# A change to a kernel

A Trainium2 kernel in raw Bass for eight cores. Each change is traced through the code before it is run; then its result is given, and at the end why.

## The inputs

The reference program's inputs, by name, type and shape, before any split over the cores:

~~~text
x: float32 [8, 256, 128]
ctx_512: float32 [8, 1601, 64]
L0_xattn_Wq: float32 [128, 128]
L0_xattn_bq: float32 [128]
L0_xattn_Wk: float32 [64, 128]
L0_xattn_bk: float32 [128]
L0_xattn_Wv: float32 [64, 128]
L0_xattn_bv: float32 [128]
L0_xattn_Wo: float32 [128, 128]
L0_xattn_bo: float32 [128]
L0_ffn_gamma1: float32 [128]
L0_ffn_Wq: float32 [128, 128]
L0_ffn_bq: float32 [128]
L0_ffn_Wdown: float32 [128, 64]
L0_ffn_bdown: float32 [64]
L0_ffn_Wup: float32 [64, 256]
L0_ffn_bup: float32 [256]
L0_ffn_Wo: float32 [128, 128]
L0_ffn_bo: float32 [128]
L0_ffn_gamma2: float32 [128]
L0_ffn_Wg: float32 [128, 8]
L0_ffn_bg: float32 [8]
L0_ffn_We: float32 [8, 128, 128]
L1_xattn_Wq: float32 [128, 1024]
L1_xattn_Wk: float32 [64, 1024]
L1_xattn_Wv: float32 [64, 1024]
L1_xattn_Wo: float32 [1024, 128]
L1_xattn_bo: float32 [128]
L1_ffn_w1: float32 [512, 128]
L1_ffn_conv_w: float32 [512, 1, 3]
L1_ffn_conv_b: float32 [512]
L1_ffn_w2: float32 [128, 512]
L2_xattn_Wq: float32 [128, 128]
L2_xattn_bq: float32 [128]
L2_xattn_Wk: float32 [64, 128]
L2_xattn_bk: float32 [128]
L2_xattn_Wv: float32 [64, 128]
L2_xattn_bv: float32 [128]
L2_ffn_macro_w: float32 [128, 4]
L2_ffn_micro_w: float32 [4, 128, 2]
L2_ffn_gate_w: float32 [8, 128, 256]
L2_ffn_up_w: float32 [8, 128, 256]
L2_ffn_down_w: float32 [8, 256, 128]
L3_xattn_Wq: float32 [128, 128]
L3_xattn_Wkv: float32 [256, 64]
L3_xattn_Wo: float32 [128, 128]
L3_ffn_gate_w: float32 [32, 128]
L3_ffn_gate_bias: float32 [32]
L3_ffn_w_gate: float32 [32, 64, 128]
L3_ffn_w_up: float32 [32, 64, 128]
L3_ffn_w_down: float32 [32, 128, 64]
L3_ffn_sh_gate: float32 [128, 128]
L3_ffn_sh_up: float32 [128, 128]
L3_ffn_sh_down: float32 [128, 128]
~~~

## The kernel

This version passes the check below. Parts that the changes do not touch are left out, as marked.

~~~python
import math
from contextlib import ExitStack
import concourse.bass as bass
from concourse import mybir
F32 = mybir.dt.float32
F16 = mybir.dt.float16
BF16 = mybir.dt.bfloat16
ALU = mybir.AluOpType
ACT = mybir.ActivationFunctionType
AX = mybir.AxisListType
P = 128
CORES = 8
B, S, D, DC, LK = 1, 256, 128, 64, 1601
NT = B * S // P
QT = S // P
KT = -(-LK // P)
LAST = LK - (KT - 1) * P
PIECES = [(0, 401), (401, 400), (801, 400), (1201, 400)]
NP_ = len(PIECES)
CB = DC + 2
LN_EPS = 1e-5
def rows(t):
    return P if t < KT - 1 else LAST
class Plan:
    def __init__(self, timed, incs, credits):
        self.steps = [op for _, op in sorted(timed, key=lambda x: x[0])]
        count = dict(credits)
        for op in self.steps:
            for n, k in incs[op["kind"]].items():
                count[n] += k
            op["count"] = dict(count)
    def run(self, emit):
        for op in self.steps:
            emit(op)
def at(op, name, less=0):
    return op["count"][name] - less
def semaphores(nc, stack, name):
    taken = []
    def clear():
        first = last = None
# ... lines 41 to 44 left out
        for first, last in runs.items():
            nc.gpsimd.sem_clear(range(first, last + 1))
        nc.all_engine_barrier()
    def sem(n):
        handle = stack.enter_context(nc.semaphore(f"{name}_{n}"))
        taken.append(handle)
        return handle
# ... lines 52 to 57 left out
        self.arrived = stack.enter_context(nc.semaphore(f"{name}_weights"))
# ... lines 59 to 65 left out
        self.all = 16 * len(self.loads)
    def tiles(self, *names):
        return [self.tile[n] for n in names]
    def load(self, sp):
        for dst, src in self.loads:
            sp.dma_start(dst, src).then_inc(self.arrived, 16)
class ContextSplit:
    def __init__(self, nc, g, stack, sem, name):
        sb = lambda n, s, d: stack.enter_context(nc.sbuf_tensor(f"{name}_{n}", s, d))
# ... lines 75 to 77 left out
    def load(self, sp):
        for half in range(2):
            sp.dma_start(self.stage[half * DC:(half + 1) * DC, :], self.g.ctxT_dram).then_inc(self.landed, 16)
# ... lines 81 to 90 left out
def layer_norm(nc, g, name, ahead, context=False):
    with ExitStack() as c:
        sem = semaphores(nc, c, name)
        sb = lambda n, s, d=F32: c.enter_context(nc.sbuf_tensor(f"{name}_{n}", s, d))
        stats = sb("stats", [P, NT, 6])
        xn = sb("xn", [P, NT, D])
        ps = c.enter_context(nc.psum_tensor(f"{name}_ps", [P, 512], F32))
        stats_done, moments_done, std_done = sem("stats_done"), sem("moments_done"), sem("std_done")
        rstd_done, xn_done, turned, xnT_done = sem("rstd_done"), sem("xn_done"), sem("turned"), sem("xnT_done")
        ctx = ContextSplit(nc, g, c, sem, name) if context else None
        block = c.enter_context(nc.Block())
        @block.sync
        def _(sp):
            if ctx:
                ctx.load(sp)
            if ahead:
                ahead.load(sp)
        @block.vector
        def _(dve):
            for t in range(NT):
                nc.vector.bn_stats(stats[:, t, :], g.x[:, t, :]).then_inc(stats_done, 1)
            for t in range(NT):
                dve.wait_ge(stats_done, t + 1)
                nc.vector.bn_aggr(g.mv[:, t, :], stats[:, t, :]).then_inc(moments_done, 1)
            dve.wait_ge(std_done, 1)
            nc.vector.reciprocal(g.rstd[:, :], g.std[:, :]).then_inc(rstd_done, 1)
            dve.wait_ge(rstd_done, 1)
            for t in range(NT):
                nc.vector.tensor_scalar(xn[:, t, :], g.x[:, t, :], g.mv[:, t, 0:1], g.rstd[:, t:t + 1], ALU.subtract, ALU.mult).then_inc(xn_done, 1)
            if ctx:
                ctx.splits(dve)
        if ctx:
            @block.gpsimd
            def _(pool):
                ctx.ones_row(pool)
        @block.scalar
        def _(act):
            act.wait_ge(moments_done, NT)
            nc.scalar.activation(g.std[:, :], g.mv[:, :, 1], ACT.Sqrt, bias=g.cols[:, 0:1]).then_inc(std_done, 1)
            act.wait_ge(turned, NT)
            nc.scalar.activation(g.xnT[:, 0, :], ps[:, 0:S], ACT.Copy).then_inc(xnT_done, 1)
            if ctx:
                ctx.casts(act)
        @block.tensor
        def _(pe):
            for t in range(NT):
                pe.wait_ge(xn_done, t + 1)
                nc.tensor.transpose(ps[:, t * P:(t + 1) * P], xn[:, t, :], g.ident[:, :]).then_inc(turned, 1)
# ... lines 139 to 145 left out
        self.jobs, self.taken = [], []
# ... lines 147 to 152 left out
        self.arrived = [sem(f"e_arrived{k}") for k in range(2)]
        self.rounded, self.low = sem("e_rounded"), sem("e_low")
    def load(self, sp):
        for m, (_, src) in enumerate(self.matrices):
            if m >= 2:
                sp.wait_ge(self.low, self.taken[m - 2])
            sp.dma_start(self.raw[m % 2][0:src.shape[0], 0:src.shape[1], :], src).then_inc(self.arrived[m % 2], 16)
    def round(self, act, job):
        m, n, c, parts = self.jobs[job]
        act.wait_ge(self.arrived[m % 2], m // 2 * 16 + 16)
        scale = WEIGHT_SCALE if len(parts) == 2 else 1.0
        self.nc.scalar.activation(parts[0][0:n, c, :], self.raw[m % 2][0:n, c, :], ACT.Copy, scale=scale).then_inc(self.rounded, 1)
    def rest(self, dve, job):
        m, n, c, parts = self.jobs[job]
        dve.wait_ge(self.rounded, job + 1)
        if len(parts) == 2:
            self.nc.vector.scalar_tensor_tensor(parts[1][:, c, :], self.raw[m % 2][:, c, :], WEIGHT_SCALE, parts[0][:, c, :],
                                                ALU.mult, ALU.subtract).then_inc(self.low, 1)
        else:
            dve.sem_inc(self.low, 1)
def small_attention(nc, g, name, w, ahead, scale, has_bo, context=False):
    H, DH, HG, W = 16, 8, 4, 32
    G = H // HG
    MROW, SUM = 24, 8
    with ExitStack() as c:
        sem = semaphores(nc, c, name)
        sb = lambda n, s, d=F32: c.enter_context(nc.sbuf_tensor(f"{name}_{n}", s, d))
        pb = lambda n, s: c.enter_context(nc.psum_tensor(f"{name}_{n}", s, F32))
        wq, wo, bq, bo = w.tiles("wq", "wo", "bq", "bo")
# ... lines 182 to 185 left out
        ctx_a, ctx_b = g.ctx_a, g.ctx_b
# ... lines 187 to 193 left out
        mx = sb("mx", [P, QT, HG, NP_])
        negm = sb("negm", [P, QT, HG, W], F16)
        prob = sb("prob", [P, 4, HG * S])
        acc = sb("acc", [P, G, S])
        rec, on, onT = sb("rec", [P, QT, H]), sb("on", [P, QT, D]), sb("onT", [P, S])
        warm = sb("warm", [P, 1])
        layer_norm(nc, g, name + "n", ahead, context)
        ps_s, ps_m = [pb(f"ps_s{i}", [P, 1024]) for i in range(2)], [pb(f"ps_m{i}", [P, 512]) for i in range(2)]
        ps_o, ps_w = pb("ps_o", [P, 512]), pb("ps_w", [P, 512])
        qk, ex, pv, mm, mr, nm = sem("scores"), sem("exped"), sem("pv"), sem("maxmm"), sem("maxed"), sem("negmax")
        mj, mf, kc, qs, qb = sem("side"), sem("side_free"), sem("k_split"), sem("q_split"), sem("q_blocks")
        ac, init, wsplit, rc = sem("acc_out"), sem("init"), sem("wsplit"), sem("recip")
        qc, hk = sem("q_out"), sem("k_high")
        pj, pf = sem("early"), sem("early_free")
        early_bank = lambda op: ps_s[op["bank"] // 2][:, op["bank"] % 2 * 512:op["bank"] % 2 * 512 + 512]
        LEAD = 5
        timed = [(-100, dict(kind="Q1", g=0)), (-99, dict(kind="Q1D", g=0))]
# ... lines 211 to 235 left out
        for _, op in timed:
            op["par"] = op.get("g", 0) % 2
        incs = {"S": dict(qk=1, ex=1), "PV": dict(pv=1), "M": dict(mm=1, mr=1), "MF": dict(nm=1), "K0": dict(mj=1, mf=1, hk=1),
                "K": dict(pj=1, pf=1), "KD": dict(kc=1), "V": dict(pj=1, pf=1), "Q1": dict(mj=1, mf=1), "Q2": dict(mj=1, mf=1),
                "Q1D": dict(qs=1, qb=1), "Q2D": dict(qs=1, qb=1), "N": dict(ac=1),
                "T": dict(mj=1, mf=1, rc=1), "W": dict(mj=1, mf=1), "O": dict(mj=1, mf=1)}
        plan = Plan(timed, incs, dict(qk=0, ex=2, pv=4, mm=0, mr=2, nm=0, mj=0, mf=1, kc=2, qs=1, qb=0, ac=0, rc=0, hk=0, pj=0, pf=4))
# ... lines 243 to 252 left out
        block = c.enter_context(nc.Block())
# ... lines 254 to 290 left out
                    nc.tensor.matmul(ps_m[op["count"]["mm"] % 2 ^ 1][:, 0:n], q_max[:, op["par"], op["j"], q * P:(q + 1) * P],
                                     k16[:, op["g"], k0:k0 + n], start=True, stop=True).then_inc(mm, 1)
# ... lines 293 to 434 left out
        def _(pool):
            def emit(op):
                k = op["kind"]
                if k == "KD":
                    pool.wait_ge(pf, at(op, "pf"))
                    (k0, n), h = PIECES[op["piece"]], op["piece"] % 2
                    nc.gpsimd.tensor_tensor(k16[:, op["g"], k0:k0 + n], kf[:, h, 0:n], kneg[:, h, 0:n], ALU.add).then_inc(kc, 1)
                elif k in ("Q1D", "Q2D") and (k, op["g"]) != ("Q1D", 0):
                    pool.wait_ge(mf, at(op, "mf"))
                    pool.wait_ge(qb, at(op, "qb", 1))
                    expand_queries(nc.gpsimd, op)
            plan.run(emit)
def wide_attention(nc, g, name, w, ahead, H, HG, DH, scale, combined, biased, experts=()):
    G = H // HG
    C1 = DC + 1
    N = HG * S
    PAIR = 2 // HG
    PB, SB, MB = 8, 3, 3
    POOLED = 9
    SV = KT - POOLED + 1
    total = B * G
    with ExitStack() as c:
        sem = semaphores(nc, c, name)
        sb = lambda n, s, d=F32: c.enter_context(nc.sbuf_tensor(f"{name}_{n}", s, d))
        pb = lambda n, s: c.enter_context(nc.psum_tensor(f"{name}_{n}", s, F32))
        wq, wk, wv, bo = w.tiles("wq", "wk", "wv", "bo")
        wo = w.tile["wo"] if combined else None
        bq = w.tile["bq"] if biased else None
        wqk = sb("wqk", [P, H, P])
        bqk = sb("bqk", [1, P]) if biased else None
        wvo = sb("wvo", [P, G, D])
        k_a, k_b, v = g.ctx_a, g.ctx_b, g.ctx_v
        q_a, q_b = sb("q_a", [P, 4, N], F16), sb("q_b", [C1, 4, N], F16)
        mx, negm = sb("mx", [P, QT, HG, NP_]), sb("negm", [P, QT, HG], F16)
        prob = sb("prob", [P, PB, N])
        sum_p, sum_v = sb("sum_p", [P, 2, N]), sb("sum_v", [P, 2, N])
        acc, rec, on = sb("acc", [P, S]), sb("rec", [P, S]), sb("on", [P, G, S])
        warm = sb("warm", [P, 1])
        split = ExpertSplit(nc, g, c, sem, name, experts) if experts else None
        layer_norm(nc, g, name + "n", ahead)
        ps_s, ps_m = [pb(f"ps_s{i}", [P, 512]) for i in range(SB)], [pb(f"ps_m{i}", [P, 512]) for i in range(MB)]
        ps_o, ps_w = pb("ps_o", [P, 512]), pb("ps_w", [P, 512])
        qk, ex, pv, mm, mr, nm = sem("scores"), sem("exped"), sem("pv"), sem("maxmm"), sem("maxed"), sem("negmax")
        mj, mf, qc = sem("side"), sem("side_free"), sem("q_cast")
        ac, od = sem("acc_out"), sem("normed")
        sp_, sv = sem("sum_pool"), sem("sum_vector")
        LEAD = 8
        timed = []
        for s in range(total):
            base = KT * s
            window = base - KT - LEAD
            f = dict(s=s, g=s % G, par=s % 2, par4=s % 4)
            q1, q2 = dict(kind="Q1", **f), dict(kind="Q2", **f)
            timed += [(window - 4.5, dict(kind="F", **f)), (window - 4, q1), (window - 3, dict(kind="Q1D", **f)), (base - LEAD - 0.1, dict(kind="MF", **f)), (base - LEAD + 0.2, q2)]
            pieces = [(j, q, k) for j in range(HG) for k in range(NP_) for q in range(QT)]
# ... lines 490 to 500 left out
        incs = {"S": dict(qk=1, ex=1), "PV": dict(pv=1), "M": dict(mm=1, mr=1), "MF": dict(nm=1),
                "Q1": dict(mj=1, mf=1, qc=1), "Q1D": {}, "Q2": dict(mj=1, mf=1), "A": dict(ac=1),
                "N": dict(mj=1, mf=1), "ND": dict(od=1), "C": {}, "O": dict(mj=1, mf=1), "OD": {}, "E": {}, "F": dict(mj=1, mf=1)}
        plan = Plan(timed, incs, dict(qk=0, ex=SB, pv=PB, mm=0, mr=MB, nm=0, mj=0, mf=1, qc=0, ac=0, od=1))
        block = c.enter_context(nc.Block())
        if experts:
            @block.sync
            def _(sp):
                split.load(sp)
        @block.tensor
        def _(pe):
            pe.sem_inc(pv, PB)
            pe.wait_ge(w.arrived, w.all)
            def emit(op):
                k = op["kind"]
                if k == "S":
# ... lines 517 to 520 left out
                    bank = ps_s[(op["count"]["qk"] - 1) % SB]
                    nc.tensor.matmul(bank[0:n, 0:N], k_a[:, t * P:t * P + n], q_a[:, op["par4"], :], start=True, stop=False)
                    nc.tensor.matmul(bank[0:n, 0:N], k_b[0:C1, t * P:t * P + n], q_b[:, op["par4"], :],
                                     start=False, stop=True).then_inc(qk, 1)
# ... lines 525 to 535 left out
                elif k == "M":
# ... lines 537 to 539 left out
                    k0, n = PIECES[op["piece"]]
                    q0 = op["j"] * S + op["q"] * P
                    r0 = DC * (op["q"] % 2)
                    nc.tensor.matmul(ps_m[(op["count"]["mm"] - 1) % MB][:, 0:n], q_a[r0:r0 + DC, op["par4"], q0:q0 + P],
                                     g.ctx_hi[r0:r0 + DC, k0:k0 + n], start=True, stop=True).then_inc(mm, 1)
                elif k in ("F", "Q1", "Q2", "N", "O"):
# ... lines 546 to 560 left out
                    elif k == "Q2":
                        pe.wait_ge(nm, at(op, "nm"))
                        for j in range(HG):
                            for q in range(QT):
                                c0 = j * S + q * P
# ... lines 566 to 570 left out
                            r = nc.tensor.matmul(ps_w[rows_ * j:rows_ * j + rows_, 0:S], g.ones[:, 0:rows_], sum_v[:, op["par"], j * S:(j + 1) * S],
                                                 start=True, stop=True)
# ... lines 573 to 582 left out
        def _(act):
# ... lines 584 to 588 left out
            def emit(op):
                k = op["kind"]
                if k == "S":
# ... lines 592 to 594 left out
                    st = op["s"]
# ... lines 596 to 603 left out
                elif k == "F":
# ... lines 605 to 611 left out
                    heads = slice(op["g"] * HG, (op["g"] + 1) * HG)
# ... lines 613 to 629 left out
        def _(dve):
# ... lines 631 to 634 left out
            def emit(op):
                k = op["kind"]
                if k == "PV" and op["t"] > POOLED:
# ... lines 638 to 640 left out
                    dst = sum_v[0:n, op["par"], :]
                    if t == POOLED + 1:
                        nc.vector.tensor_tensor(dst, prob[:, (m - 1) % PB, :], prob[:, m % PB, :], ALU.add).then_inc(sv, 2)
                    else:
                        dve.wait_ge(sv, op["s"] * SV + (t - POOLED + SV))
                        nc.vector.tensor_tensor(dst, dst, prob[0:n, m % PB, :], ALU.add).then_inc(sv, 1)
                elif k == "C":
                    dve.wait_ge(sp_, op["s"] * POOLED + 2 * POOLED)
                    dve.wait_ge(sv, op["s"] * SV + 2 * SV - 1)
                    dst = sum_v[:, op["par"], :]
                    nc.vector.tensor_tensor(dst, dst, sum_p[:, op["par"], :], ALU.add).then_inc(sv, 1)
                elif k == "M":
                    if op["first"] and op["count"]["nm"] > 0:
                        dve.wait_ge(nm, at(op, "nm"))
                    dve.wait_ge(mm, at(op, "mm"))
                    n = PIECES[op["piece"]][1]
                    nc.vector.reduce_max(mx[:, op["q"], op["j"], op["piece"]:op["piece"] + 1],
                                         ps_m[(op["count"]["mm"] - 1) % MB][:, 0:n], AX.X).then_inc(mr, 1)
                elif k == "E":
                    split.rest(dve, op["job"])
                elif k == "MF":
                    dve.wait_ge(mr, at(op, "mr"))
                    nc.vector.tensor_reduce(negm[:, :, :], mx[:, :, :, :], AX.X, ALU.max, negate=True).then_inc(nm, 1)
                elif k == "Q1D":
                    dve.wait_ge(qc, at(op, "qc"))
                    nc.vector.scalar_tensor_tensor(q_b[0:DC, op["par4"], :], q_a[0:DC, op["par4"], :], g.cols[0:DC, 5:6],
                                                   ps_w[0:DC, 0:N], ALU.mult, ALU.add).then_inc(mf, 1)
                elif k == "ND":
                    dve.wait_ge(mj, at(op, "mj"))
                    nc.vector.reciprocal(rec[:, :], ps_w[:, 0:S]).then_inc(mf, 1)
                    dve.wait_ge(mf, at(op, "mf"))
                    dve.wait_ge(ac, at(op, "ac"))
                    nc.vector.tensor_tensor(on[:, op["g"], :], acc[:, :], rec[:, :], ALU.mult).then_inc(od, 1)
                elif k == "OD":
                    dve.wait_ge(mj, at(op, "mj"))
                    xb = g.xb[:, 0, :]
                    nc.vector.tensor_tensor(xb, ps_w[:, 0:S], xb, ALU.add).then_inc(mf, 1)
            plan.run(emit)
        @block.gpsimd
        def _(pool):
            pool.sem_inc(sp_, POOLED)
            def emit(op):
                if op["kind"] == "PV" and 0 < op["t"] < POOLED:
                    m = op["count"]["pv"] - PB - 1
                    pool.wait_ge(ex, at(op, "pv", PB - SB))
                    dst = sum_p[:, op["par"], :]
                    if op["t"] == 1:
                        if op["s"] >= 2:
                            pool.wait_ge(sv, op["s"] * SV)
# ... lines 690 to 695 stand in the diff
    def __init__(self, n, nbuf, order):
        self.n, self.nbuf, self.order = n, nbuf, order
    def run(self, engine, emit):
        n, nb = self.n, self.nbuf
        for s in range(n + max(off for _, off in self.order)):
            for kind, off in self.order:
                if 0 <= s - off < n:
                    emit(kind, s - off, (s - off) % nb)
    def done(self, engine, sem, t):
        engine.wait_ge(sem, t + (1 + self.nbuf))
    def free(self, engine, sem, t):
        engine.wait_ge(sem, t + 1)
    def free1(self, engine, sem, t):
        engine.wait_ge(sem, t + self.nbuf)
def moments(nc, g, name, ahead, rms=False):
    with ExitStack() as c:
        sem = semaphores(nc, c, name)
        stats = c.enter_context(nc.sbuf_tensor(f"{name}_stats", [P, NT, 6], F32))
        sq = c.enter_context(nc.sbuf_tensor(f"{name}_sq", [P, NT, 2], F32))
        stats_done, moments_done, std_done, rstd_done = sem("stats_done"), sem("moments_done"), sem("std_done"), sem("rstd_done")
        with nc.Block() as block:
            @block.sync
            def _(sp):
                ahead.load(sp)
            @block.vector
            def _(dve):
                for t in range(NT):
                    nc.vector.bn_stats(stats[:, t, :], g.x[:, t, :]).then_inc(stats_done, 1)
                for t in range(NT):
                    dve.wait_ge(stats_done, t + 1)
                    nc.vector.bn_aggr(g.mv[:, t, :], stats[:, t, :]).then_inc(moments_done, 1)
                dve.wait_ge(std_done, 1)
                nc.vector.reciprocal(g.rstd[:, :], g.std[:, :]).then_inc(rstd_done, 1)
                if rms:
                    dve.wait_ge(rstd_done, 1)
                    nc.vector.tensor_tensor(sq[:, :, 0], g.rstd[:, :], g.rstd[:, :], ALU.mult).then_inc(rstd_done, 1)
                    dve.wait_ge(rstd_done, 2)
                    nc.vector.tensor_tensor(sq[:, :, 1], sq[:, :, 0], g.mv[:, :, 1], ALU.mult).then_inc(rstd_done, 1)
                    dve.wait_ge(std_done, 2)
                    nc.vector.reciprocal(g.rrms[:, :], g.rms[:, :]).then_inc(rstd_done, 1)
            @block.scalar
            def _(act):
                act.wait_ge(moments_done, NT)
                nc.scalar.activation(g.std[:, :], g.mv[:, :, 1], ACT.Sqrt, bias=g.cols[:, 0:1]).then_inc(std_done, 1)
                if rms:
                    act.wait_ge(rstd_done, 3)
                    nc.scalar.activation(g.rms[:, :], sq[:, :, 1], ACT.Sqrt, bias=g.cols[:, 6:7]).then_inc(std_done, 1)
def head_mix_ffn(nc, g, name, w, ahead):
    H, DH, E = 16, 8, 8
    C3 = 3 * D
    with ExitStack() as c:
        sem = semaphores(nc, c, name)
        sb = lambda n, s, d=F32: c.enter_context(nc.sbuf_tensor(f"{name}_{n}", s, d))
        pb = lambda n, s, d=F32: c.enter_context(nc.psum_tensor(f"{name}_{n}", s, d))
# ... lines 750 to 752 left out
        with ExitStack() as c1:
            sb1 = lambda n, s, d=F32: c1.enter_context(nc.sbuf_tensor(f"{name}_{n}", s, d))
            pb1 = lambda n, s, d=F32: c1.enter_context(nc.psum_tensor(f"{name}_{n}", s, d))
            wqkv, wdT, wup, wo, bdown, brow, bo, gamma = w.tiles("wq", "wdT", "wup", "wo", "bdown", "brow", "bo", "gamma1")
            bdb, bias = sb1("bdb", [DC, P]), sb1("bias", [P, C3])
# ... lines 758 to 765 left out
            folded, ready, biased = sem("folded"), sem("ready"), sem("biased")
# ... lines 767 to 770 left out
            MULTIPLIED, POOLED = 9, 10
# ... lines 772 to 785 left out
            def _(pe):
# ... lines 787 to 794 left out
                def emit(kind, t, b):
# ... lines 796 to 814 left out
            def _(act):
# ... lines 816 to 818 left out
                def emit(kind, t, b):
# ... lines 820 to 837 left out
            def _(pool):
                pool.sem_inc(s["prod"], NB)
                pool.sem_inc(s["weigh"], NB)
                def emit(kind, t, b):
                    if kind == "prod":
                        done(pool, s["qkv"], t)
                        free(pool, s["att"], t)
                        nc.gpsimd.tensor_tensor(*products(b, 0, MULTIPLIED), ALU.mult).then_inc(s[kind], 1)
                    elif kind == "weigh":
                        done(pool, s["exp"], t)
                        free(pool, s["mix"], t + 2)
                        nc.gpsimd.tensor_tensor(*weighted(b, 0, POOLED), ALU.mult).then_inc(s[kind], 1)
                flow.run(pool, emit)
            @block.vector
            def _(dve):
# ... lines 853 to 860 left out
                def emit(kind, t, b):
# ... lines 862 to 909 left out
        with ExitStack() as c1:
            sb1 = lambda n, s, d=F32: c1.enter_context(nc.sbuf_tensor(f"{name}b_{n}", s, d))
# ... lines 912 to 931 left out
                def emit(kind, t, b):
                    if kind == "turn":
                        free1(pe, s["zT"], t)
                        nc.tensor.transpose(ps_t[:, 0:P], z2[:, t, :], g.ident[:, :]).then_inc(s[kind], 1)
                    elif kind == "mm":
                        done(pe, s["zT"], t)
                        free1(pe, s["logit"], t)
                        free(pe, s["scale"], t + 2)
                        nc.tensor.matmul(ps_g[:, 0:E], zT[:, b, :], wg[:, :], start=True, stop=True)
                        for k in range(2):
                            r = nc.tensor.matmul(ps_e[b % 2][:, k * 512:(k + 1) * 512], zT[:, b, :], we[:, k * 512:(k + 1) * 512], start=True, stop=True)
                        r.then_inc(s[kind], 1)
# ... lines 944 to 1000 left out
WEIGHT_SCALE = 128.0
# ... lines 1002 to 1007 left out
        sem = semaphores(nc, c, name)
        sb = lambda n, s, d=F32: c.enter_context(nc.sbuf_tensor(f"{name}_{n}", s, d))
        pb = lambda n, s, d=F32: c.enter_context(nc.psum_tensor(f"{name}_{n}", s, d))
# ... lines 1011 to 1208 left out
def expert_ffn(nc, g, name, w, ahead, NF, FE, shared, routing, beside):
# ... lines 1210 to 1212 left out
    NR = wr.shape[1]
    NE = 32 if shared else 8
    NX = NE + shared
    REP = max(1, FE // P)
    EARLY, LAG, HB = len(beside), 4, 6
    with ExitStack() as c:
# ... lines 1219 to 1238 left out
        cast, split, o_out, o_turned, added = sem("cast"), sem("split"), sem("o_out"), sem("o_turned"), sem("added")
# ... lines 1240 to 1309 left out
        def _(pool):
            pool.sem_inc(split, 2)
            pool.wait_ge(z_high, 1)
            nc.gpsimd.tensor_tensor(z16[1][:, :], g.xnT[:, 0, :], z16[0][:, :], ALU.subtract).then_inc(z_low, 1)
            for m in range(NC):
                pool.wait_ge(cast, m + 1)
                nc.gpsimd.tensor_tensor(h2[:, m % HB, :], h[:, m % 2, :], h1[:, m % HB, :], ALU.subtract).then_inc(split, 1)
        @block.vector
        def _(dve):
            dve.sem_inc(hid, 2)
            dve.sem_inc(su_done, 2)
            count, taken = [0], [0]
# ... lines 1322 to 1348 left out
            xb = g.xb[:, 0, :]
            nc.vector.tensor_tensor(xb, ps_o[:, 0:S], xb, ALU.add).then_inc(added, 1)
class PairedRouting:
    G, EPS = 4, 1e-9
    @staticmethod
    def tiles(sb, w):
        return dict(top=sb("r_top", [P, NT]), eq=sb("r_eq", [P, NT, 4]), den=sb("r_den", [P, NT]), inv=sb("r_inv", [P, NT]),
                    us=sb("r_us", [P, NT, 4]), ui=sb("r_ui", [P, NT, 4]), order=w.tile["order"], done=sb("r_done", [P, 1]))
    @staticmethod
    def route(nc, step, sg, comb, x):
        G = PairedRouting.G
# ... lines 1360 to 1376 left out
class GroupedRouting:
    G, PER, TOPG, SCALE, TAKEN = 8, 4, 4, 2.5, -3.0e38
    @staticmethod
    def tiles(sb, w):
        E = 32
        return dict(bias=w.tile["bias"], sc=sb("r_sc", [P, NT, E]), hi=sb("r_hi", [P, NT, 8, 2]), lo=sb("r_lo", [P, NT, 8, 2]),
                    a=sb("r_a", [P, NT, 8]), b=sb("r_b", [P, NT, 8]), gs=sb("r_gs", [P, NT, 8]),
                    gt=sb("r_gt", [P, NT, 8, 8]), eq=sb("r_eq", [P, NT, 8, 8]), before=w.tile["before"],
                    m8=sb("r_m8", [P, NT, 8]), left=sb("r_left", [P, NT, E]), w=sb("r_w", [P, NT, E]), sum=sb("r_sum", [P, NT]),
                    inv=sb("r_inv", [P, NT]), done=sb("r_done", [P, 1]))
    @staticmethod
    def route(nc, step, sg, comb, x):
        R, v, E = GroupedRouting, nc.vector, 32
# ... lines 1390 to 1424 left out
WIDE = ("wq", "wk", "wv", "bo")
# ... lines 1426 to 1429 left out
def network(nc, a, out):
    with ExitStack() as c:
# ... lines 1432 to 1443 left out
        g.xb3 = g.x[:, :, :].rearrange("p (b q) d -> p b q d", q=QT)
        g.meant = g.mv[:, :, 0].rearrange("p (b q) -> p q b", q=QT)
        g.rstdt = g.rstd[:, :].rearrange("p (b q) -> p q b", q=QT)
        g.rms, g.rrms = sb("rms", [P, NT]), sb("rrms", [P, NT])
        g.ones2 = sb("ones2", [1, S])
        g.ident16 = sb("ident16", [P, P], F16)
        g.ctx_a, g.ctx_b, g.ctx_v = sb("ctx_a", [P, LK], F16), sb("ctx_b", [CB, LK], F16), sb("ctx_v", [P, KT, DC])
        g.ctx_hi = sb("ctx_hi", [P, LK], F16)
        g.ctxT_dram = a["ctxT"]
        g.experts = {n: dict(w16=[[sb(f"{n}_w{k}_{h}", a[n]["wg"].shape, F16) for h in range(2)] for k in range(3)],
                             sel=sb(f"{n}_sel", a[n]["sel"].shape, F16)) for n in ("f2", "f3")}
        arrived, made, copied = (c.enter_context(nc.semaphore(n)) for n in ("arrived", "made", "copied"))
        experts = [(g.experts[n], a[n]) for n in ("f2", "f3")]
        twice = {"wv": ([P, 1, D], [(slice(k * DC, (k + 1) * DC), slice(None), slice(None)) for k in range(2)])}
        beside_keys = {"wq": ([P, 3 * D], [(slice(None), slice(0, D))])}
# ... lines 1459 to 1465 stand in the diff
            ("a3", lambda w, ahead: small_attention(nc, g, "a3", w, ahead, 8 ** -0.5, False), SMALL, {}),
            ("f3", lambda w, ahead: expert_ffn(nc, g, "f3", w, ahead, 2176, 64, True, GroupedRouting, (8, 13, 17, 21)), ("wr", "bias", "before"), {}),
        ]
        words = lambda name, names, views: sum(math.prod(views[n][0][1:] if n in views else a[name][n].shape[1:]) for n in names)
        rooms = [sb(f"weights{k}", [P, max(words(name, names, views) for name, _, names, views in phases[k::2])]) for k in range(2)]
        def weights(k):
            name, _, names, views = phases[k]
            return Weights(nc, c, name, {n: a[name][n] for n in names}, views, rooms[k % 2])
        w = weights(0)
        with nc.Block() as block:
            @block.sync
            def _(sp):
                sp.dma_start(g.x[:, :, :], a["x"]).then_inc(arrived, 16)
                sp.dma_start(g.ident[:, :], a["ident"]).then_inc(arrived, 16)
                sp.dma_start(g.cols[:, :], a["cols"]).then_inc(arrived, 16)
                sp.dma_start(g.blocks32[:, :], a["blocks"]).then_inc(arrived, 16)
                sp.dma_start(g.ctx_v[:, :, :], a["ctxV"]).then_inc(arrived, 16)
                w.load(sp)
                sp.wait_ge(arrived, 80)
            @block.vector
            def _(dve):
                nc.vector.memset(g.ones2[:, :], 1.0)
                nc.vector.memset(g.ones[:, :], 1.0).then_inc(made, 1)
                dve.wait_ge(arrived, 80)
                nc.vector.tensor_copy(g.blocks[:, :], g.blocks32[:, :]).then_inc(made, 1)
                nc.vector.tensor_copy(g.ident16[:, :], g.ident[:, :]).then_inc(made, 1)
                dve.wait_ge(made, 3)
        for k, (_, run, _, _) in enumerate(phases):
            ahead = weights(k + 1) if k + 1 < len(phases) else None
            run(w, ahead)
            w = ahead
        with nc.Block() as block:
            @block.sync
            def _(sp):
                sp.dma_start(out, g.x[:, :, :]).then_inc(copied, 16)
                sp.wait_ge(copied, 16)
def laid_out(inputs):
# ... lines 1503 to 1513 left out
    cols = np.zeros((P, 10), np.float32)
# ... lines 1515 to 1526 left out
    def small(name, Wq, bq, Wk, bk, Wv, bv, Wo, bo):
        wq = np.zeros((P, 16, 32), np.float32)
        wk = np.zeros((CB, 16, 32), np.float32)
        wv = np.zeros((CB, 16, 32), np.float32)
        b = np.zeros((4, 32, 4), np.float32)
        for r in range(3):
            wq[:, :, 8 * r:8 * r + 8] = Wq.reshape(D, 16, 8)
            wk[:DC, :, 8 * r:8 * r + 8] = Wk.reshape(DC, 16, 8)
            if bk is not None:
                wk[DC:, :, 8 * r:8 * r + 8] = bk.reshape(16, 8)
                b[:, 8 * r:8 * r + 8, :] = bq.reshape(4, 4, 8).transpose(1, 2, 0)
        wk[DC:, :, 24] = 1
        wv[:DC, :, 0:8] = Wv.reshape(DC, 16, 8)
        if bv is not None:
            wv[DC:, :, 0:8] = bv.reshape(16, 8)
        wv[DC:, :, 8] = 1
        twice = lambda m: np.concatenate([m[:DC], m[:DC]])
        for n, v, s in (("wq", wq, (P, 4, P)), ("wk_a", twice(wk), (P, 4, P)), ("wk_b", wk, (CB, 4, P)),
                        ("wv_a", twice(wv), (P, 4, P)), ("wv_b", wv, (CB, 4, P)), ("wo", Wo, (P, D)),
                        ("bq", b, (P, 4)), ("bo", bo if bo is not None else np.zeros(D, np.float32), (1, D))):
            a[f"{name}.{n}"] = v.reshape(s)
    small("a0", *(f[f"L0_xattn_{n}"] for n in ("Wq", "bq", "Wk", "bk", "Wv", "bv", "Wo", "bo")))
    Wkv = f["L3_xattn_Wkv"]
    small("a3", f["L3_xattn_Wq"].T, None, Wkv[:D].T, None, Wkv[D:].T, None, f["L3_xattn_Wo"].T, None)
# ... lines 1551 to 1557 stand in the diff
    h = {k[7:]: v for k, v in f.items() if k.startswith("L0_ffn_")}
    a["f0.wq"], a["f0.wdT"], a["f0.wup"], a["f0.wo"] = h["Wq"], h["Wdown"].T, h["Wup"], h["Wo"]
    a["f0.bdown"], a["f0.bo"] = h["bdown"][:, None], h["bo"][None]
    a["f0.brow"] = np.concatenate([h["bq"], h["bup"]])[None]
    a["f0.gamma1"], a["f0.gamma2"] = h["gamma1"][:, None], h["gamma2"][:, None]
    a["f0.wg"], a["f0.bg"] = h["Wg"], np.broadcast_to(h["bg"], (P, 8))
    a["f0.we"] = h["We"].transpose(1, 0, 2).reshape(D, 8 * D)
    h = {k[7:]: v for k, v in f.items() if k.startswith("L1_ffn_")}
    a["f1.w1"] = h["w1"].T
    a["f1.w2"] = h["w2"].T.reshape(4, P, D).transpose(1, 0, 2).reshape(P, 512)
    a["f1.convw"] = h["conv_w"].reshape(4, P, 3).transpose(1, 0, 2)
    a["f1.convb"] = h["conv_b"].reshape(4, P).T
    h = {k[7:]: v for k, v in f.items() if k.startswith("L2_ffn_")}
    a["f2.wr"] = np.concatenate([h["macro_w"], h["micro_w"].transpose(1, 0, 2).reshape(D, 8)], 1)
# ... lines 1572 to 1605 left out
~~~

## The check

Each version is built for the chip and then run in the instruction-level simulator with its race detector on. The run must end, and the outputs must be finite and agree with the reference within bounds. A version can fail by a data race, a semaphore race, a deadlock, NaN or inf, wrong values, a read of memory that it has not written, or a refusal by the build. The simulator fills memory that was never written with NaN and refuses most reads of bytes that still belong to an earlier tile. The race detector takes semaphore waits and drains, with what follows from them, as order. Queue order serves between TensorE's matmuls and transposes, except in the row-tile case below; on another engine it does not order a compute instruction's write after an earlier compute instruction's read, whatever the distance. It also counts as data races, when nothing orders them, two engines on one PSUM bank and 32-partition quadrant, reads included; two matmuls from different row tiles of one tiling mode into one bank and quadrant; and two Pool instructions in which different Q7 cores both read or both write the same 16 partitions, the cores being counted from each operand's start partition. A wait on an engine's compute instruction covers its earlier compute instructions. Most reads of SBUF or PSUM bytes last written under another tensor's name are refused, padding included.

## Change 1, to the kernel above

~~~diff
--- before.py
+++ after.py
@@ -690,6 +690,278 @@
                         nc.gpsimd.tensor_tensor(dst, prob[:, (m - 1) % PB, :], prob[:, m % PB, :], ALU.add).then_inc(sp_, 2)
                     else:
                         pool.wait_ge(sp_, op["s"] * POOLED + (op["t"] + POOLED))
+                        nc.gpsimd.tensor_tensor(dst, dst, prob[:, m % PB, :], ALU.add).then_inc(sp_, 1)
+            plan.run(emit)
+def folded_attention(nc, g, name, w, ahead, scale, experts):
+    H, HG = 16, 2
+    G = H // HG
+    C1 = DC + 1
+    N = HG * S
+    SB, MB, PB = 2, 2, 4
+    CHUNKS = [list(range(2 * c, min(2 * c + 2, KT))) for c in range(-(-KT // 2))]
+    NCH = len(CHUNKS)
+    POOLED = 4
+    VSUMS = 4
+    with ExitStack() as c:
+        sem = semaphores(nc, c, name)
+        sb = lambda n, s, d=F32: c.enter_context(nc.sbuf_tensor(f"{name}_{n}", s, d))
+        pb = lambda n, s: c.enter_context(nc.psum_tensor(f"{name}_{n}", s, F32))
+        wq, wk, wv, wo, bo = w.tiles("wq", "wk", "wv", "wo", "bo")
+        wqk, wvo = sb("wqk", [P, H, 2, DC]), sb("wvo", [P, G, D])
+        stats, xn = sb("stats", [P, NT, 6]), sb("xn", [P, NT, D])
+        q_a, q_b = sb("q_a", [P, 4, N], F16), sb("q_b", [C1, 4, N], F16)
+        mx, negm = sb("mx", [P, QT, HG, NP_]), sb("negm", [P, QT, HG], F16)
+        prob = sb("prob", [P, PB, 2 * N])
+        sum_p, sum_v = sb("sum_p", [P, 2, 2 * N]), sb("sum_v", [P, 2, N])
+        acc, rec, on = sb("acc", [P, S]), sb("rec", [P, S]), sb("on", [P, S])
+        warm = sb("warm", [P, 1])
+        split = ExpertSplit(nc, g, c, sem, name, experts)
+        ps_s, ps_m = [pb(f"ps_s{i}", [P, 2 * N]) for i in range(SB)], [pb(f"ps_m{i}", [P, 512]) for i in range(MB)]
+        ps_o, ps_w = pb("ps_o", [P, 512]), pb("ps_w", [P, 512])
+        stats_done, moments_done, std_done = sem("stats_done"), sem("moments_done"), sem("std_done")
+        rstd_done, xn_done, turned, xnT_done = sem("rstd_done"), sem("xn_done"), sem("turned"), sem("xnT_done")
+        fold, folded = sem("fold"), sem("folded")
+        qk, ex, pv, mm, mr, nm = sem("scores"), sem("exped"), sem("pv"), sem("maxmm"), sem("maxed"), sem("negmax")
+        mj, mf, qc = sem("side"), sem("side_free"), sem("q_cast")
+        ac, od = sem("acc_out"), sem("normed")
+        sp_, sv = sem("sum_pool"), sem("sum_vector")
+        LEAD = 4.5
+        timed = [(-KT - LEAD - 0.5, dict(kind="FQ"))]
+        timed += [(-KT - LEAD + 0.6 + s, dict(kind="FV", s=s)) for s in range(G)]
+        timed.append((-KT - LEAD + G + 0.7, dict(kind="FVC")))
+        for s in range(G):
+            base = KT * s
+            window = base - KT - LEAD
+            f = dict(s=s, par=s % 2, par4=s % 4)
+            q1, q2 = dict(kind="Q1", **f), dict(kind="Q2", **f)
+            timed += [(window - 3, q1), (window - 2.9, dict(kind="Q1D", **f)), (base - LEAD - 0.1, dict(kind="MF", **f)), (base - LEAD + 0.2, q2)]
+            pieces = [(j, q, k) for j in range(HG) for k in range(NP_) for q in range(QT)]
+            for i, (j, q, k) in enumerate(pieces):
+                timed.append((window + i * KT / len(pieces), dict(kind="M", j=j, q=q, piece=k, first=i == 0, queries=q1, **f)))
+            for k in range(NCH):
+                timed += [(base + 2 * k - 2, dict(kind="S", chunk=k, queries=q2, **f)), (base + 2 * k + 0.5, dict(kind="PV", chunk=k, **f))]
+            timed += [(base + KT - 0.4, dict(kind="A", **f)), (base + KT + 0.6, dict(kind="C", **f)),
+                      (base + KT + 2.2, dict(kind="N", **f)), (base + KT + 2.3, dict(kind="ND", **f)),
+                      (base + KT + 4.2, dict(kind="O", **f)), (base + KT + 5.2, dict(kind="OD", **f))]
+        timed += [(-4 + (G * KT + 1) * k / len(split.jobs), dict(kind="E", job=k)) for k in range(len(split.jobs))]
+        incs = {"S": dict(qk=1, ex=1), "PV": dict(pv=1), "M": dict(mm=1, mr=1), "MF": dict(nm=1),
+                "Q1": dict(mj=1, mf=1, qc=1), "Q1D": {}, "Q2": dict(mj=1, mf=1), "A": dict(ac=1),
+                "N": dict(mj=1, mf=1), "ND": dict(od=1), "C": {}, "O": dict(mj=1, mf=1), "OD": {}, "E": {},
+                "FQ": {}, "FV": {}, "FVC": {}}
+        plan = Plan(timed, incs, dict(qk=0, ex=SB, pv=PB, mm=0, mr=MB, nm=0, mj=0, mf=1, qc=0, ac=0, od=1))
+        def height(op):
+            return rows(CHUNKS[op["chunk"]][0])
+        block = c.enter_context(nc.Block())
+        @block.sync
+        def _(sp):
+            if ahead:
+                ahead.load(sp)
+            split.load(sp)
+        @block.tensor
+        def _(pe):
+            pe.sem_inc(pv, PB)
+            pe.wait_ge(w.arrived, w.all)
+            def fold_queries(h0, h1):
+                for h in range(h0, h1):
+                    r = nc.tensor.matmul(ps_s[0][:, h * DC:(h + 1) * DC], wq[:, h, :], wk[:, h, :], start=True, stop=True)
+                r.then_inc(fold, 1)
+            fold_queries(0, H // 2)
+            for t in range(NT):
+                pe.wait_ge(xn_done, t + 1)
+                nc.tensor.transpose(ps_o[:, t * P:(t + 1) * P], xn[:, t, :], g.ident[:, :]).then_inc(turned, 1)
+            def emit(op):
+                k = op["kind"]
+                if k == "S":
+                    if op["chunk"] == 0:
+                        pe.wait_ge(mf, at(op["queries"], "mf"))
+                    pe.wait_ge(ex, at(op, "ex", SB))
+                    slot = ps_s[(op["count"]["qk"] - 1) % SB]
+                    for i, t in enumerate(CHUNKS[op["chunk"]]):
+                        n, bank = rows(t), slice(i * N, (i + 1) * N)
+                        nc.tensor.matmul(slot[0:n, bank], g.ctx_a[:, t * P:t * P + n], q_a[:, op["par4"], :], start=True, stop=False)
+                        r = nc.tensor.matmul(slot[0:n, bank], g.ctx_b[0:C1, t * P:t * P + n], q_b[:, op["par4"], :], start=False, stop=True)
+                    r.then_inc(qk, 1)
+                elif k == "PV":
+                    m = op["count"]["pv"] - PB - 1
+                    if op["chunk"] == 0 and op["count"]["ac"] > 0:
+                        pe.wait_ge(ac, at(op, "ac"))
+                    pe.wait_ge(ex, at(op, "pv", PB - SB))
+                    for i, t in enumerate(CHUNKS[op["chunk"]]):
+                        n = rows(t)
+                        for j in range(HG):
+                            r = nc.tensor.matmul(ps_o[DC * j:DC * j + DC, 0:S], g.ctx_v[0:n, t, :],
+                                                 prob[0:n, m % PB, i * N + j * S:i * N + (j + 1) * S], start=t == 0, stop=t == KT - 1)
+                    r.then_inc(pv, 1)
+                elif k == "M":
+                    if op["first"]:
+                        pe.wait_ge(mf, at(op["queries"], "mf"))
+                    pe.wait_ge(mr, at(op, "mr", MB))
+                    k0, n = PIECES[op["piece"]]
+                    q0 = op["j"] * S + op["q"] * P
+                    nc.tensor.matmul(ps_m[(op["count"]["mm"] - 1) % MB][:, 0:n], q_a[:, op["par4"], q0:q0 + P],
+                                     g.ctx_a[:, k0:k0 + n], start=True, stop=True).then_inc(mm, 1)
+                elif k == "FQ":
+                    fold_queries(H // 2, H)
+                elif k == "FV":
+                    for j in range(HG):
+                        h = op["s"] * HG + j
+                        r = nc.tensor.matmul(ps_s[1][DC * j:DC * j + DC, op["s"] * D:(op["s"] + 1) * D], wv[:, h, :], wo[:, h, :], start=True, stop=True)
+                    r.then_inc(fold, 1)
+                elif k in ("Q1", "Q2", "N", "O"):
+                    pe.wait_ge(mf, at(op, "mf", 1))
+                    if k == "Q1":
+                        if op["s"] == 0:
+                            pe.wait_ge(xnT_done, 1)
+                        if op["s"] in (0, G // 2):
+                            pe.wait_ge(folded, 1 + (op["s"] > 0))
+                        for j in range(HG):
+                            r = nc.tensor.matmul(ps_w[:, j * S:(j + 1) * S], wqk[:, op["s"] * HG + j, :, :].rearrange("p k c -> p (k c)"),
+                                                 g.xnT[:, 0, :], start=True, stop=True)
+                    elif k == "Q2":
+                        pe.wait_ge(nm, at(op, "nm"))
+                        for j in range(HG):
+                            for q in range(QT):
+                                c0 = j * S + q * P
+                                r = nc.tensor.matmul(ps_w[DC:C1, c0:c0 + P], negm[:, q, j:j + 1], g.ident16[:, :], start=True, stop=True)
+                    elif k == "N":
+                        pe.wait_ge(sv, (op["s"] + 1) * VSUMS)
+                        for j in range(HG):
+                            r = nc.tensor.matmul(ps_w[DC * j:DC * j + DC, 0:S], g.ones[:, 0:DC], sum_v[:, op["par"], j * S:(j + 1) * S],
+                                                 start=True, stop=True)
+                    elif k == "O":
+                        pe.wait_ge(od, at(op, "od"))
+                        if op["s"] == 0:
+                            pe.wait_ge(folded, 3)
+                        for q in range(QT):
+                            r = nc.tensor.matmul(ps_w[:, q * D:(q + 1) * D], on[:, q * P:(q + 1) * P], wvo[:, op["s"], :], start=True, stop=True)
+                    r.then_inc(mj, 1)
+            plan.run(emit)
+        @block.scalar
+        def _(act):
+            act.sem_inc(ex, SB)
+            def queries_folded(half):
+                act.wait_ge(fold, 1 + half)
+                heads = slice(half * H // 2, (half + 1) * H // 2)
+                nc.scalar.activation(wqk[:, heads, :, :],
+                                     ps_s[0][:, half * 512:(half + 1) * 512].rearrange("p (h c) -> p h c", c=DC)[:, :, None, :].broadcast_to([P, H // 2, 2, DC]),
+                                     ACT.Copy, scale=scale).then_inc(folded, 1)
+            act.wait_ge(moments_done, NT)
+            nc.scalar.activation(g.std[:, :], g.mv[:, :, 1], ACT.Sqrt, bias=g.cols[:, 0:1]).then_inc(std_done, 1)
+            nc.scalar.activation(warm[:, :], g.ones[:, 0:1], ACT.Exp)
+            queries_folded(0)
+            act.wait_ge(turned, NT)
+            nc.scalar.activation(g.xnT[:, 0, :], ps_o[:, 0:S], ACT.Copy).then_inc(xnT_done, 1)
+            def emit(op):
+                k = op["kind"]
+                if k == "S":
+                    n, width = height(op), N * len(CHUNKS[op["chunk"]])
+                    act.wait_ge(qk, at(op, "qk"))
+                    act.wait_ge(pv, at(op, "qk"))
+                    st, ch = op["s"], op["chunk"]
+                    if ch >= PB:
+                        act.wait_ge(sp_, st * POOLED + max(1, ch - PB))
+                    elif st > 0 and ch + NCH - PB <= POOLED:
+                        act.wait_ge(sp_, (st - 1) * POOLED + ch + NCH - PB)
+                    elif st > 0:
+                        act.wait_ge(sv, (st - 1) * VSUMS + ch + NCH - PB - POOLED)
+                    m = op["count"]["qk"] - 1
+                    nc.scalar.activation(prob[0:n, m % PB, 0:width], ps_s[m % SB][0:n, 0:width], ACT.Exp).then_inc(ex, 1)
+                elif k == "FQ":
+                    queries_folded(1)
+                elif k == "FVC":
+                    act.wait_ge(fold, 2 + G)
+                    nc.scalar.activation(wvo[:, :, :].rearrange("p s d -> p (s d)"), ps_s[1][:, :], ACT.Copy).then_inc(folded, 1)
+                elif k == "Q1":
+                    act.wait_ge(mj, at(op, "mj"))
+                    nc.scalar.activation(q_a[:, op["par4"], :], ps_w[:, 0:N], ACT.Copy).then_inc(qc, 1)
+                elif k == "Q2":
+                    act.wait_ge(mj, at(op, "mj"))
+                    nc.scalar.activation(q_b[DC:C1, op["par4"], :], ps_w[DC:C1, 0:N], ACT.Copy).then_inc(mf, 1)
+                elif k == "E":
+                    split.round(act, op["job"])
+                elif k == "A":
+                    act.wait_ge(pv, at(op, "pv"))
+                    act.wait_ge(od, at(op, "od"))
+                    nc.scalar.activation(acc[:, :], ps_o[:, 0:S], ACT.Copy).then_inc(ac, 1)
+            plan.run(emit)
+        @block.vector
+        def _(dve):
+            dve.sem_inc(mr, MB)
+            dve.sem_inc(mf, 1)
+            dve.sem_inc(od, 1)
+            for t in range(NT):
+                nc.vector.bn_stats(stats[:, t, :], g.x[:, t, :]).then_inc(stats_done, 1)
+            for t in range(NT):
+                dve.wait_ge(stats_done, t + 1)
+                nc.vector.bn_aggr(g.mv[:, t, :], stats[:, t, :]).then_inc(moments_done, 1)
+            dve.wait_ge(std_done, 1)
+            nc.vector.reciprocal(g.rstd[:, :], g.std[:, :]).then_inc(rstd_done, 1)
+            dve.wait_ge(rstd_done, 1)
+            for t in range(NT):
+                nc.vector.tensor_scalar(xn[:, t, :], g.x[:, t, :], g.mv[:, t, 0:1], g.rstd[:, t:t + 1], ALU.subtract, ALU.mult).then_inc(xn_done, 1)
+            dve.wait_ge(w.arrived, w.all)
+            dve.wait_ge(xn_done, NT)
+            nc.vector.tensor_tensor(g.x[:, :, :], g.x[:, :, :], bo[:, None, :].broadcast_to([P, NT, D]), ALU.add).then_inc(xn_done, 1)
+            def emit(op):
+                k = op["kind"]
+                if k == "PV" and op["chunk"] > POOLED:
+                    m = op["count"]["pv"] - PB - 1
+                    dve.wait_ge(ex, at(op, "pv", PB - SB))
+                    if op["chunk"] == POOLED + 1:
+                        nc.vector.tensor_tensor(sum_v[:, op["par"], :], prob[:, m % PB, 0:N], prob[:, m % PB, N:2 * N], ALU.add).then_inc(sv, 1)
+                    else:
+                        n = height(op)
+                        dst = sum_v[0:n, op["par"], :]
+                        dve.wait_ge(sv, op["s"] * VSUMS + 1)
+                        nc.vector.tensor_tensor(dst, dst, prob[0:n, m % PB, 0:N], ALU.add).then_inc(sv, 1)
+                elif k == "C":
+                    dst = sum_v[:, op["par"], :]
+                    dve.wait_ge(sp_, (op["s"] + 1) * POOLED)
+                    for half in range(2):
+                        dve.wait_ge(sv, op["s"] * VSUMS + 2 + half)
+                        nc.vector.tensor_tensor(dst, dst, sum_p[:, op["par"], half * N:(half + 1) * N], ALU.add).then_inc(sv, 1)
+                elif k == "M":
+                    if op["first"] and op["count"]["nm"] > 0:
+                        dve.wait_ge(nm, at(op, "nm"))
+                    dve.wait_ge(mm, at(op, "mm"))
+                    n = PIECES[op["piece"]][1]
+                    nc.vector.reduce_max(mx[:, op["q"], op["j"], op["piece"]:op["piece"] + 1],
+                                         ps_m[(op["count"]["mm"] - 1) % MB][:, 0:n], AX.X).then_inc(mr, 1)
+                elif k == "E":
+                    split.rest(dve, op["job"])
+                elif k == "MF":
+                    dve.wait_ge(mr, at(op, "mr"))
+                    nc.vector.tensor_reduce(negm[:, :, :], mx[:, :, :, :], AX.X, ALU.max, negate=True).then_inc(nm, 1)
+                elif k == "Q1D":
+                    dve.wait_ge(qc, at(op, "qc"))
+                    nc.vector.scalar_tensor_tensor(q_b[0:DC, op["par4"], :], q_a[0:DC, op["par4"], :], g.cols[0:DC, 5:6],
+                                                   ps_w[0:DC, 0:N], ALU.mult, ALU.add).then_inc(mf, 1)
+                elif k == "ND":
+                    dve.wait_ge(mj, at(op, "mj"))
+                    nc.vector.reciprocal(rec[:, :], ps_w[:, 0:S]).then_inc(mf, 1)
+                    dve.wait_ge(mf, at(op, "mf"))
+                    dve.wait_ge(ac, at(op, "ac"))
+                    nc.vector.tensor_tensor(on[:, :], acc[:, :], rec[:, :], ALU.mult).then_inc(od, 1)
+                elif k == "OD":
+                    dve.wait_ge(mj, at(op, "mj"))
+                    if op["s"] == 0:
+                        dve.wait_ge(xn_done, NT + 1)
+                    xb = g.xb[:, 0, :]
+                    nc.vector.tensor_tensor(xb, ps_w[:, 0:S], xb, ALU.add).then_inc(mf, 1)
+            plan.run(emit)
+        @block.gpsimd
+        def _(pool):
+            def emit(op):
+                if op["kind"] == "PV" and 0 < op["chunk"] <= POOLED:
+                    m = op["count"]["pv"] - PB - 1
+                    pool.wait_ge(ex, at(op, "pv", PB - SB))
+                    dst = sum_p[:, op["par"], :]
+                    if op["chunk"] == 1:
+                        if op["s"] >= 2:
+                            pool.wait_ge(sv, (op["s"] - 1) * VSUMS)
+                        nc.gpsimd.tensor_tensor(dst, prob[:, (m - 1) % PB, :], prob[:, m % PB, :], ALU.add).then_inc(sp_, 1)
+                    else:
+                        pool.wait_ge(sp_, op["s"] * POOLED + op["chunk"] - 1)
                         nc.gpsimd.tensor_tensor(dst, dst, prob[:, m % PB, :], ALU.add).then_inc(sp_, 1)
             plan.run(emit)
 class Flow:
@@ -1459,7 +1731,7 @@
         phases = [
             ("a0", lambda w, ahead: small_attention(nc, g, "a0", w, ahead, 8 ** -0.5, True, context=True), SMALL, {}),
             ("f0", lambda w, ahead: head_mix_ffn(nc, g, "f0", w, ahead), HEAD_MIX, beside_keys),
-            ("a1", lambda w, ahead: wide_attention(nc, g, "a1", w, ahead, 16, 2, 64, 64 ** -0.5, True, False, experts), WIDE + ("wo",), {}),
+            ("a1", lambda w, ahead: folded_attention(nc, g, "a1", w, ahead, 64 ** -0.5, experts), WIDE + ("wo",), {}),
             ("f1", lambda w, ahead: conv_ffn(nc, g, "f1", w, ahead), CONV, {}),
             ("a2", lambda w, ahead: wide_attention(nc, g, "a2", w, ahead, 1, 1, 128, 1.0, False, True), WIDE + ("bq",), twice),
             ("f2", lambda w, ahead: expert_ffn(nc, g, "f2", w, ahead, 2048, 256, False, PairedRouting, (8, 13)), ("wr", "order"), {}),
@@ -1551,7 +1823,7 @@
     heads = lambda m: m.reshape(m.shape[0], 16, 64).transpose(2, 1, 0)
     a["a1.wq"], a["a1.wk"], a["a1.wv"] = (heads(f["L1_xattn_" + n]) for n in ("Wq", "Wk", "Wv"))
     a["a1.wo"] = f["L1_xattn_Wo"].reshape(16, 64, D).transpose(1, 0, 2)
-    a["a1.bo"] = f["L1_xattn_bo"][None]
+    a["a1.bo"] = np.broadcast_to(f["L1_xattn_bo"], (P, D))
     a["a2.wq"], a["a2.wk"] = f["L2_xattn_Wq"].T[:, None], f["L2_xattn_Wk"].T[:, None]
     a["a2.wv"] = f["L2_xattn_Wv"][:, None]
     a["a2.bq"], a["a2.bo"] = f["L2_xattn_bq"][:, None], f["L2_xattn_bv"][None]
~~~

### Trace

1. Hunks in order.
   - New `folded_attention`: PSUM tensors `ps_s0/1` [P,1024], `ps_m0/1`, `ps_o`, `ps_w`; ring `prob` of 4 slots × 1024; `sum_p`, `sum_v`; norm inlined (no `layer_norm` block); new semaphores `fold`, `folded`; weight folding through `ps_s`.
   - Phase list: a1 calls it in place of `wide_attention`.
   - `a1.bo` becomes [P, D] by `broadcast_to`.

2. Sizes. KT=13, LAST=65, N=512, G=8. CHUNKS has 7 entries; chunk 6 is [12] alone. PSUM: 2×2 banks + 2 + 1 + 1 = 8 banks, and no `layer_norm` bank is needed now. SBUF: `prob` keeps 16 KiB, `sum_p` grows by 4 KiB, `on` shrinks from 8 KiB to 1 KiB, and `xn`/`stats` were allocated inside before. No net growth. `bo` counts `shape[1:]` = 128 words in the room either way.

3. Folding shapes. `heads` gives wq [64,16,128], wk and wv [64,16,64]; wo is [64,16,128]. `fold_queries` writes [128,64] per head, 16×64=1024 columns. FV writes [64,128] at partitions 64j, columns s·128 up to 1024. All have row start 0, so no two row tiles meet in a bank. Nothing accumulates there, so repeated `start=True` does no harm.

4. Fold counts. `fold`: 1 before the plan, 2 at FQ, 10 after eight FV; FVC waits `2 + G` = 10. `folded`: 1, 2, 3, all from ScalarE. Q1 waits 1 at s=0 and 2 at s=4 (heads 8 onward); O waits 3 at s=0. Does FQ write a bank that ScalarE is reading? FQ goes to columns 512:1024, another bank, and Q1 had already waited `folded` 1.

5. Could the first scores overwrite `ps_s` while folding is being evacuated? S chunk 0 (time -2) sees `ex` credit only, but also waits `mf` of Q2 (time -4.3). That increment comes from ScalarE after its FQ (-18) and FVC (-8.8), and a wait covers that engine's earlier instructions. Both slots are free by then.

6. Norm prologue. DVE: stats, aggr behind `stats_done`, reciprocal behind `std_done`, xn behind `rstd_done`. The transposes use `ps_o`; ScalarE reads it after `turned` 2; PE waits `xnT_done` in Q1 s=0, long before the first PV writes `ps_o`. The bias add writes `g.x` in place after `dve.wait_ge(xn_done, NT)`, covering both xn reads and the earlier bn_stats, and after `w.arrived` for `bo`. The first OD waits `xn_done` 3. PE's waits on 1 and 2 are met by the ordered xn instructions.

7. Side bank `ps_w`. Times modulo 13: N 2.2, ND 2.3, O 4.2, OD 5.2, Q1 5.5, Q1D 5.6, Q2 8.7. Each PE use waits `mf` less 1, so increments by DVE and ScalarE are chained. First trip: initial mf=1, Q1 waits 1; Q1D makes 2; Q2 waits 2; ScalarE makes 3. ScalarE and DVE both read the bank in Q1/Q1D, but DVE waits `qc`. N increments `mj`; ND and OD see the right count since no other side use lies between.

8. Score ring. The n-th S waits `ex` ≥ n with initial 2, so exp n-2 is done: two slots. PV waits `ex` = n+2, which is exp n. ScalarE waits `pv` ≥ n with initial 4, so PV n-4 is done.

9. Other readers of `prob`, overwritten four chunks later.
   - ch 4, 5, 6 replace chunks 0, 1, 2: waits `sp_` 4st+1, +1, +2. The pool's first add reads chunks 0 and 1, its second chunk 2: exact.
   - Next stage ch 0, 1 replace 3, 4: `sp_` 4(st-1)+3, +4: exact.
   - ch 2, 3 replace 5, 6: `sv` 4(st-1)+1, +2: the two DVE adds: exact.

   These producers stand earlier in the plan (for example ch 2 of the next stage at base+15 against PV chunk 5 at base+10.5), so no cycle forms.

10. Sums. Pool makes 4 increments per stage (chunks 1 to 4); each later add waits for the one before, so Q7 cores are ordered. `sum_p` reuse at s≥2 waits `sv` ≥ 4(s-1), the end of C for s-2. DVE: chunk 5 gives +1, chunk 6 waits 4s+1, C waits 4s+2 and 4s+3; N waits 4(s+1). VSUMS=4 agrees. Is `sum_v[par]` rewritten while N of s-2 reads it? ND of s-2 made DVE wait `mj` first. Chunk 6 touches only 65 rows and 512 columns, so unwritten prob rows are not read.

11. PV accumulation. j=0 covers quadrants 0-1, j=1 quadrants 2-3 of `ps_o`; `start` only at t=0, so neither group clears the other: as the Trainium skill's PSUM page has it, the clear covers one bank on the quadrants written. A waits all 7(s+1) PVs, and `od` for acc's reader in ND(s-1); PV chunk 0 of the next stage waits `ac`.

12. Single-buffered `on` and `rec`. ND(s) at base+15.3 follows OD(s-1) at base+5.2 on DVE, which waited `mj` of O(s-1), which waited `od`. Both the PE read and DVE's own earlier read of `rec` are thus ordered. `xb` adds are chained through O's wait on `mf`.

13. Maxima. 16 pieces run from base-17.5 to base-5.3; MF at base-4.6 waits all. The next stage's first M is at base-4.5 and waits `nm` on DVE. `negm` reuse: PE's Q2(s-1) precedes the M matmuls whose `mm` DVE has waited. Using `ctx_a` with all 128 rows of `q_a` gives the high-part query against the same keys S uses, so the shift is a close maximum.

14. `q_a`/`q_b` four deep: last readers of stage s-4 end at base-42 on PE, before Q1(s) at base-20.5, whose `mj` ScalarE waits and whose `qc` DVE waits. Operands: Pool touches SBUF only; each DVE instruction has at most one PSUM input; SBUF input pairs start at partition 0.

15. Expert split: job order is the plan order on ScalarE and DVE, and SP's `low` waits refer to earlier jobs. The constructor is partly left out but not altered. `ahead.load` fills the room of the finished phase.

16. Weighing. No count, order or shape failed. The riskiest new access is ScalarE's reuse of `prob` while Pool or DVE may still sum it; the `sp_`/`sv` branches close it for every chunk. Next is scores over the folding banks, closed by `pe.wait_ge(mf, at(op["queries"], "mf"))`. The forecast is that the version will pass, the remaining doubt being the left-out helper lines.

Verdict before the run: it passes the check (chance of passing: 85 in 100).

### Result

The version passed the check. It also gave the right result on a Trainium2 chip.

## Why change 1 passed

A near version failed with a data race:

~~~text
RaceCondition: Single-core race (core 0)
WRITE(x_sb) without proper synchronization with prior op READ(x_sb) which is DVE instruction #225, but this WRITE is only synchronized with DVE instructions through #224.
Prior Instruction I-3499 : DVE TensorScalarPtr wait:S[a1_rstd_done]>=1 out=[dt.float32@a1_xn_set:[[256, 128], [1, 128]]] in=[dt.float32@x_sb_set:[[256, 128], [1, 128]], dt.float32@mv_set:[[4, 128], [1, 1]], dt.float32@rstd_set:[[2, 128], [1, 1]]] op0=AluOpType.subtract reverse0=False op1=AluOpType.mult reverse1=False apply_transpose=False is_tensor_scalar_addr=False is_scalar_tensor_tensor=False is_tensor_tensor_scan=False negate_second_output=False  update:S[a1_xn_done]++1
[cut]
~~~

From that version to this one:

~~~diff
--- before.py
+++ after.py
@@ -901,4 +901,5 @@
                 nc.vector.tensor_scalar(xn[:, t, :], g.x[:, t, :], g.mv[:, t, 0:1], g.rstd[:, t:t + 1], ALU.subtract, ALU.mult).then_inc(xn_done, 1)
             dve.wait_ge(w.arrived, w.all)
+            dve.wait_ge(xn_done, NT)
             nc.vector.tensor_tensor(g.x[:, :, :], g.x[:, :, :], bo[:, None, :].broadcast_to([P, NT, D]), ALU.add).then_inc(xn_done, 1)
             def emit(op):
~~~

The easiest place to break is the bias add, which rewrites `g.x` in place on VectorE. Just before it, two `tensor_scalar` instructions on the same engine read `g.x` to form `xn`. `dve.wait_ge(xn_done, NT)` makes VectorE wait until both have completed, and a wait covers the engine's earlier instructions, `bn_stats` among them.

The near version lacks only that wait. Its message names a READ of `x_sb`, DVE instruction #225, the `TensorScalarPtr` that waits `S[a1_rstd_done]>=1` and updates `S[a1_xn_done]`. The write is synchronized only through #224, likely the reciprocal covered by `rstd_done`. The added line waits on exactly the semaphore that the reading instruction increments. `dve.wait_ge(w.arrived, w.all)` could not stand in for it, since it waits on weight DMAs.

The deciding rule comes from the check: outside TensorE, queue order does not order a compute instruction's write after an earlier compute instruction's read. The Trainium skill's VectorE page warns that the DRAIN does not make a same-engine read-after-write safe; it does not state the write-after-read case. The near version on a chip: not run.

Later, `dve.wait_ge(xn_done, NT + 1)` orders the first `OD` after the bias add. The `prob` slots are kept by ScalarE's `pv`, `sp_` and `sv` waits.

The trace in hindsight. The forecast was right. Step 6 decided it: it quoted the wait and tied it to both reads of `g.x`, though step 16 ranked the `prob` ring as riskier.

Step 7 is false in "Q2 waits 2; ScalarE makes 3". `Q1` of stage 1 stands at -7.5, between `Q1` of stage 0 at -20.5 and `Q2` of stage 0 at -4.3. So that second `Q1` waits 2, its `Q1D` makes 3, `Q2` waits 3 and ScalarE makes 4. The chain still holds.

Step 13 is false in "Q2(s-1) precedes the M matmuls": the first piece, at base-17.5, comes before `Q2` at base-17.3; the other 15 follow, which suffices.

Step 13's maximum rested on the unprinted contents of `ctx_a`, and step 15 on left-out lines of `ExpertSplit`; the pass settles both for this check.

To carry over. When a norm is inlined and its input is then updated in place on the same VectorE queue, check for a wait on the semaphore of the last instructions that read that input; a wait on weights or on an earlier statistic does not cover them.
